# A change to a kernel

A Trainium2 kernel in raw Bass. Each change is traced through the code before it is run; then its result is given, and at the end why.

## The inputs

From the reference program:

~~~python
kernel_name = 'mk_cond_seq_d2_seqx_r4_8fc394'
~~~

The reference program's inputs, by name, type and shape:

~~~text
x: float32 [64, 64, 256]
cond_1024: float32 [64, 256]
mask_BxS_bf0: bool [64, 64]
L0_cond_w_adaln1: float32 [512, 256]
L0_cond_b_adaln1: float32 [512]
L0_cond_w_adaln2: float32 [512, 256]
L0_cond_b_adaln2: float32 [512]
L0_cond_wq: float32 [256, 256]
L0_cond_bq: float32 [256]
L0_cond_wk: float32 [256, 256]
L0_cond_bk: float32 [256]
L0_cond_wv: float32 [256, 256]
L0_cond_bv: float32 [256]
L0_cond_wo: float32 [256, 256]
L0_cond_bo: float32 [256]
L0_cond_w1: float32 [1024, 256]
L0_cond_b1: float32 [1024]
L0_cond_w2: float32 [256, 1024]
L0_cond_b2: float32 [256]
L1_cond_Wc: float32 [256, 1536]
L1_cond_bc: float32 [1536]
L1_cond_Wq: float32 [256, 256]
L1_cond_bq: float32 [256]
L1_cond_Wk: float32 [256, 256]
L1_cond_bk: float32 [256]
L1_cond_Wv: float32 [256, 256]
L1_cond_bv: float32 [256]
L1_cond_Wo: float32 [256, 256]
L1_cond_bo: float32 [256]
L1_cond_W1: float32 [256, 1024]
L1_cond_b1: float32 [1024]
L1_cond_W2: float32 [1024, 256]
L1_cond_b2: float32 [256]
~~~

## The kernel

This version passes the check below. Parts that the changes do not touch are left out, as marked.

~~~python
from contextlib import ExitStack
import numpy as np
import concourse.bass as bass
from concourse import mybir
from concourse.alu_op_type import AluOpType as ALU
ACT = mybir.ActivationFunctionType
AX = mybir.AxisListType
F32 = mybir.dt.float32
F32R = mybir.dt.float32r
U8 = mybir.dt.uint8
P = 128
B, S, H = 64, 64, 256
NH = 16
HD = H // NH
MLP = 1024
EPS = 1e-5
GB = 4
G = GB * S
T = G // P
C = H // P
NG = B // GB
HC = MLP // P
HP = HC // 2
ROUNDS = NG // 2 - 1
HT = 4
RT = 2
PAIR = 2 * (HD + 1)
NPAIR = NH // 2
# ... lines 29 to 37 left out
COLS, NCOLS = {}, 0
# ... lines 39 to 43 left out
class Unit:
    def __init__(self, r, c):
        self.static = isinstance(r, int)
        self.index = 4 * r + c
        self.layer = c % 4 // 2
        self.stream = c % 2
        self.turn = r + c // 4
        self.group = 2 * r + 2 * (c // 4) + c % 2
def build(nc, x, cond_t, mask, pieces, cols, rows, ident_in, out):
    ctx = ExitStack()
    with ctx:
        def sb(name, shape, dt=F32):
            return ctx.enter_context(nc.sbuf_tensor(name, shape, dt))
# ... lines 57 to 63 left out
        wvo = [[sb(f"wvo{l}{h}", [P, C, 2 * H], F32R) for h in ("hi", "lo")] for l in range(2)]
        w1 = [[sb(f"w1{l}{h}", [P, 2, C, MLP // 2], F32R) for h in ("hi", "lo")] for l in range(2)]
        w2 = [[sb(f"w2{l}{h}", [P, HC, H], F32R) for h in ("hi", "lo")] for l in range(2)]
        ring = sb("ring", [P, RING, PIECE])
        ident = sb("ident", [P, P])
        col = sb("col", [P, NCOLS])
        row = sb("row", [P, len(ROWS), H])
        mask8 = sb("mask8", [P, NG * T, S], U8)
# ... lines 72 to 77 stand in the diff
        xres = [sb(f"xres{s}", [P, T, H]) for s in "AB"]
        xout = sb("xout", [P, T, H])
        gate_rows = xout[0:B, :, :]
        part = [sb(f"part{w}", [P, T, H]) for w in range(2)]
        gate = [sb(f"gate{w}", [P, T, H]) for w in range(2)]
# ... lines 83 to 87 left out
        mod = [sb(f"mod{w}", [P, C, G]) for w in range(2)]
        nrm = [[sb(f"nrm{w}{h}", [P, C, G], F32R) for h in ("hi", "lo")] for w in range(2)]
        maskf = sb("maskf", [P, T, S])
        qt = sb("qt", [P, C, G])
        kt = sb("kt", [P, C, G])
        kheads = sb("kheads", [P, C, HT, G])
        vt = sb("vt", [P, T, H])
        vswap = sb("vswap", [P, T, H])
        vpairs = sb("vpairs", [P, GB, NPAIR, PAIR])
        prob = sb("prob", [P, T, RT, C * HT, S])
        top = sb("top", [P, T, RT, C * HT])
        probt = sb("probt", [P, T, RT, 4, P])
        inv = sb("inv", [P, T, NH])
        yn = sb("yn", [P, T, H])
        yt = [sb(f"yt{h}", [P, C, G], F32R) for h in ("hi", "lo")]
        hid = sb("hid", [P, 2, 2, G])
        ht = [sb(f"ht{h}", [P, HC, G], F32R) for h in ("hi", "lo")]
# ... lines 105 to 123 stand in the diff
                eng.wait_ge(s[name], per * (u.index - back) + k)
        def await_group(eng, name, u, back=0, per=1, k=1):
            if not u.static or u.group >= back:
                eng.wait_ge(s[name], per * (u.group - back) + k)
        def await_alone(eng, name, u, back=0, per=1, k=1):
            if not u.static or u.index >= back:
                eng.wait_ge(s[name], per * (u.index - back) + k)
# ... lines 131 to 149 stand in the diff
            return ap.bitcast(F32)
        def split_parts(name):
            kind, l = name[:2], int(name[2])
            if kind == "qk":
                return [w[:, :, :].rearrange("p c n -> p (c n)") for w in wqk[l]]
            if kind == "vo":
                return [w[:, :, :].rearrange("p c n -> p (c n)") for w in wvo[l]]
            part_no = "ab".index(name[3])
# ... lines 158 to 161 left out
        def await_piece(eng, name):
            n = PIECES.index(name)
            eng.wait_ge(s[f"piece_in{n % RING}"], 16 * (n // RING) + 16)
        def staged(name):
            return ring[:, PIECES.index(name) % RING, :]
        def run_slots(eng, slot):
# ... lines 168 to 170 left out
            with eng.Fori(1, ROUNDS) as i:
                for q in range(1, 5):
                    slot(Unit(i, q), Unit(i, q - 1), Unit(i, q + 1))
            for q in range(1, 4):
                slot(Unit(ROUNDS, q), Unit(ROUNDS, q - 1), Unit(ROUNDS, q + 1) if q < 3 else None)
            slot(None, Unit(ROUNDS, 3), None)
        block = ctx.enter_context(nc.Block())
        @block.sync
        def _(sp):
# ... lines 180 to 186 stand in the diff
                for half in range(2):
                    sp.dma_start(gate[w][64 * half:64 * half + 64, :, :],
                                 gates_g[u.group, w, half].partition_broadcast(64)).then_inc(s[f"gate_in{w}"], 16)
            def load_piece(n):
                if n >= RING:
                    old = PIECES[n - RING]
                    if old in ADAPTIVE:
                        sp.wait_ge(s["ada_mm"], ADAPTIVE.index(old) + 1)
                    else:
                        sp.wait_ge(s["w_hi"], SPLIT.index(old) + 1)
                        sp.wait_ge(s["w_lo"], SPLIT.index(old) + 1)
                sp.dma_start(ring[:, n % RING, :], pieces[n]).then_inc(s[f"piece_in{n % RING}"], 16)
            load_x(Unit(0, 0))
            sp.dma_start(ident[:, :], ident_in).then_inc(s["const_in"], 16)
            sp.dma_start(cond[:, :, :], cond_t.rearrange("(c p) b -> p c b", p=P)).then_inc(s["const_in"], 16)
            sp.dma_start(col[:, :], cols).then_inc(s["const_in"], 16)
            load_piece(0)
            load_piece(1)
            sp.dma_start(row[:, :, :], rows.partition_broadcast(P)).then_inc(s["const_in"], 16)
# ... lines 206 to 212 left out
            sp.wait_ge(s["ada_read"], ADA_READS)
            sp.dma_start(gates_dram.rearrange("w b f -> b w f"), gate_rows[:, :, :]).then_inc(s["gate_out"], 16)
            sp.wait_ge(s["gate_out"], 16)
            def swap_values(u):
                await_unit(sp, "v_done", u)
                await_unit(sp, "vpairs_done", u, back=1, per=4, k=4)
                for half in range(2):
                    sp.dma_start(vswap[64 * half:64 * half + 64, :, :], vt[64 - 64 * half:128 - 64 * half, :, :])\
                      .then_inc(s["v_swapped"], 16)
            def slot(a, m, nx):
                if a is not None:
                    swap_values(a)
                if m is not None and m.layer == 1:
                    load_gate(1, m)
# ... lines 227 to 233 stand in the diff
                    if q in (2, 3):
                        load_x(Unit(i, q + 2))
                    slot(Unit(i, q), Unit(i, q - 1), Unit(i, q + 1))
            slot(Unit(0, 0), None, Unit(0, 1))
            round_(0)
            with sp.Fori(1, ROUNDS) as i:
# ... lines 240 to 243 left out
            sp.wait_ge(s["out_stored"], 16 * NG)
        @block.tensor
        def _(pe):
            def product(o, n_k, lhs, rhs, moving=False, lo_wait=None):
                for k in range(n_k):
                    for weight in range(2):
                        pair = (weight, 0) if moving else (0, weight)
                        pe.matmul(o, lhs(k, pair[0]), rhs(k, pair[1]), start=(k == 0 and weight == 0), stop=False)
                if lo_wait is not None:
                    lo_wait()
# ... lines 254 to 259 stand in the diff
                    for c in range(C):
                        mm = pe.transpose(bk[:, c * G + t * P:c * G + (t + 1) * P],
                                          src[:, t, c * P:(c + 1) * P], ident[:, :])
                return mm
            def turn_norm0(u):
                await_unit(pe, "xn0", u, per=T, k=T)
                turn(xn[0], b_turn).then_inc(s["turned0"], 1)
            def adaptive(name):
                n = ADAPTIVE.index(name)
                await_piece(pe, name)
                if n:
                    pe.wait_ge(s["ada_read"], sum(READS[:n]))
# ... lines 272 to 275 left out
                for j in FEATURE_CHUNKS[name]:
                    for k in range(C):
                        mm = pe.matmul(b_mlp[:, j * B:(j + 1) * B], w[:, k, j * P:(j + 1) * P], cc[:, k, :],
                                       start=(k == 0), stop=(k == C - 1))
                if name in GATE_COLUMNS:
                    a = GATE_COLUMNS[name]
                    for k in range(C):
                        mm = pe.matmul(b_mlp[0:B, 256:512], cc[:, k, :], w[:, k, a:a + H],
                                       start=(k == 0), stop=(k == C - 1))
                mm.then_inc(s["ada_mm"], 1)
            def project(u):
                w, x_ = wqk[u.layer], nrm[0]
                await_unit(pe, "hi0", u)
                for which, name, free in ((1, "k_mm", "pt_dve"), (0, "q_mm", "pt_act")):
                    await_unit(pe, free, u, back=1, per=T, k=1)
                    for c in range(C):
                        a = which * H + c * P
                        mm = product(b_mix[which][:, c * G:(c + 1) * G], C, lambda k, h: w[h][:, k, a:a + P],
                                     lambda k, h: x_[h][:, k, :], moving=True,
                                     lo_wait=lambda: which == 1 and c == 0 and await_unit(pe, "lo0", u))
# ... lines 296 to 321 stand in the diff
            def hidden(u, a):
# ... lines 323 to 358 stand in the diff
                    mm.then_inc(s["pt_mm"], 1)
            def values(u, t):
                for r in range(RT):
                    if t == 0 and r == 0:
                        await_alone(pe, "vpairs_done", u, per=4, k=4)
                    await_alone(pe, ("pt_act", "pt_dve")[r], u, per=T, k=t + 1)
                    for q in range(4):
                        pair = 4 * (q // 2) + 2 * r + q % 2
                        for j in range(2):
                            mm = pe.matmul(b_y[t][64 * j:64 * j + 64, pair * PAIR:(pair + 1) * PAIR],
                                           probt[:, t, r, q, 64 * j:64 * j + 64], vpairs[:, 2 * t + j, pair, :],
                                           start=True, stop=True)
                mm.then_inc(s["pv_mm"], 1)
            def turn_y(u):
                await_unit(pe, "y_done", u, per=T, k=T)
# ... lines 374 to 384 stand in the diff
            def slot(a, m, nx):
                first = m is None
                if a is not None:
# ... lines 388 to 398 stand in the diff
                if first:
                    for name in ADAPTIVE[1:]:
                        adaptive(name)
                if a is not None:
                    turn_probs(a, m, 0)
# ... lines 404 to 416 stand in the diff
            run_slots(pe, slot)
        @block.scalar
        def _(act):
            def split_hi(name):
# ... lines 421 to 427 stand in the diff
                    await_unit(act, "v_mm", u, back=1)
                act.activation(nrm[w][0][:, :, :], mod[w][:, :, :], ACT.Copy).then_inc(s[f"hi{w}"], 1)
            act.wait_ge(s["const_in"], 16 * CONSTS)
            act.activation(silu_cond[:, :, :], cond[:, :, :], ACT.Silu).then_inc(s["silu"], 1)
            for name in PIECES[:EARLY]:
                if name in SPLIT:
                    split_hi(name)
            norm_hi(0, Unit(0, 0))
            def slot(a, m, nx):
                if a is not None:
                    for name, dst in (("k", kt), ("q", qt)):
                        await_unit(act, f"{name}_mm", a)
                        if name == "q":
                            await_unit(act, "score_mm", a, back=1, per=4, k=4)
                        else:
                            await_unit(act, "kheads_done", a, back=1, per=HT, k=HT)
                        for c in range(C):
                            act.activation(dst[:, c, :], b_mix["qk".index(name)][:, c * G:(c + 1) * G], ACT.Identity,
                                           bias=c_(f"b{name}{a.layer}", c)).then_inc(s[f"{name}_done"], 1)
                if m is not None:
                    norm_hi(1, m)
# ... lines 449 to 461 stand in the diff
                    for name in PIECES[EARLY:]:
                        if name in SPLIT:
                            split_hi(name)
                if a is not None:
                    for t in range(T):
                        for r in range(RT):
                            await_unit(act, "shifted", a, per=4, k=2 * t + r + 1)
                            act.activation(prob[:, t, r], prob[:, t, r], ACT.Exp, scale=SCORE_SCALE[a.layer])\
                               .then_inc(s["exp_done"], 1)
                    for t in range(T):
                        await_unit(act, "pt_mm", a, per=4, k=2 * t + 1)
                        await_unit(act, "pv_mm", a, back=1, per=T, k=T)
                        act.activation(probt[:, t, 0], b_pt[t][0][:, :].rearrange("p (q n) -> p q n", q=4), ACT.Copy)\
                           .then_inc(s["pt_act"], 1)
                    await_unit(act, "y_turned", a)
                    await_unit(act, "wo_mm", a, back=1)
# ... lines 478 to 483 stand in the diff
            def split_lo(name):
                dve.wait_ge(s["w_hi"], SPLIT.index(name) + 1)
                hi, lo = split_parts(name)
                dve.tensor_tensor(lo, staged(name), raw(hi), ALU.subtract).then_inc(s["w_lo"], 1)
            def adaptive(name):
                n = ADAPTIVE.index(name)
                dve.wait_ge(s["ada_mm"], n + 1)
                for j, (dst, chunk, plus) in FEATURE_TARGETS(name, scale, shift).items():
                    dve.tensor_scalar(dst[:, chunk, :], b_mlp[:, j * B:(j + 1) * B], c_(name, j), plus,
                                      ALU.add, ALU.add).then_inc(s["ada_read"], 1)
                if name in GATE_COLUMNS:
# ... lines 495 to 503 stand in the diff
                await_unit(dve, f"aggr{w}", u, per=T, k=T)
                dve.tensor_scalar(var_eps[w][:, :], moments[w][:, :, 1], EPS, None, ALU.add).then_inc(s[f"var{w}"], 1)
            def normed(w, u, src):
                await_unit(dve, f"rstd{w}", u)
                await_unit(dve, f"turned{w}", u, back=1)
                for t in range(T):
                    dve.tensor_scalar(xn[w][:, t, :], src[:, t, :], moments[w][:, t, 0:1], rstd[w][:, t:t + 1],
# ... lines 511 to 542 stand in the diff
                else:
                    await_unit(dve, "v_done", u)
                    await_unit(dve, "pv_mm", u, back=1, per=T, k=T)
                for odd in range(2):
                    half = slice(64 * odd, 64 * odd + 64)
# ... lines 548 to 555 stand in the diff
                    await_unit(dve, "score_mm", u, per=4, k=k)
                    await_unit(dve, "pt_mm", u, back=1, per=4, k=4)
                    if u.layer == 0:
                        dve.tensor_tensor(dst, src, maskf[:, t, :].unsqueeze(1).broadcast_to([P, C * HT, S]),
                                          ALU.add).then_inc(s["masked"], 1)
                        await_group(dve, "masked", u, per=4, k=k)
                        src = dst
                    dve.tensor_reduce(top[:, t, r, :], src, AX.X, ALU.max).then_inc(s["topped"], 1)
                    await_unit(dve, "topped", u, per=4, k=k)
                    dve.tensor_tensor(dst, src, top[:, t, r, :].unsqueeze(2).broadcast_to([P, C * HT, S]),
                                      ALU.subtract).then_inc(s["shifted"], 1)
            dve.memset(vpairs[:, :, :, :], 0.0).then_inc(s["dve_ready"], 1)
            dve.wait_ge(s["dve_ready"], 1)
            dve.memset(vpairs[0:64, :, :, HD:HD + 1], 1.0).then_inc(s["dve_ready"], 1)
            dve.memset(vpairs[64:128, :, :, PAIR - 1:PAIR], 1.0).then_inc(s["dve_ready"], 1)
# ... lines 571 to 584 stand in the diff
                    await_unit(dve, "score_mm", a, back=1, per=4, k=4)
# ... lines 586 to 611 stand in the diff
                            split_lo(name)
# ... lines 613 to 713 stand in the diff
ADA_READS = sum(READS)
CONSTS = 6
def FEATURE_TARGETS(name, scale, shift):
    one, none = (scale, 1.0), (shift, 0.0)
    parts = {"ada1": {0: (one, 0, 0), 2: (none, 0, 0)}, "ada2": {0: (one, 0, 1), 2: (none, 0, 1)},
             "c0": {0: (none, 1, 0), 2: (one, 1, 0)}, "c1": {2: (none, 1, 1)}, "c2": {0: (one, 1, 1)}}[name]
    return {j + c: (kind[0][l][w], c, kind[1]) for j, (kind, l, w) in parts.items() for c in range(C)}
# ... lines 721 to 759 left out
~~~

## The check

Each version is built for the chip and then run in the instruction-level simulator with its race detector on. The run must end, and the outputs must be finite and agree with the reference within bounds. A version can fail by a data race, a semaphore race, a deadlock, NaN or inf, wrong values, a read of memory that it has not written, or a refusal by the build. The simulator fills memory that was never written with NaN and refuses most reads of bytes that still belong to an earlier tile.

## Change 1, to the kernel above

~~~diff
--- before.py
+++ after.py
@@ -72,6 +72,7 @@
         cond = sb("cond", [P, C, B])
         silu_cond = sb("silu_cond", [P, C, B])
         minus_half = sb("minus_half", [P, T])
+        table_probe = sb("table_probe", [P, 1])
         scale = [[sb(f"scale{l}{w}", [P, C, B]) for w in range(2)] for l in range(2)]
         shift = [[sb(f"shift{l}{w}", [P, C, B]) for w in range(2)] for l in range(2)]
         xin = [sb(f"xin{s}", [P, T, H]) for s in "AB"]
@@ -105,19 +106,21 @@
         b_turn = bank("b_turn")
         b_mix = [bank("b_mix0"), bank("b_mix1")]
         b_score = [[bank(f"b_score{t}{r}") for r in range(RT)] for t in range(T)]
+        b_hid = b_mix + [b_turn, b_mix[0]]
         b_y = [b_score[t][0] for t in range(T)]
         b_wo = b_score[0][1]
         b_yt = b_score[1][1]
+        b_v = b_score[1][1]
         b_pt = [b_mix, [b_score[1][1], b_score[0][1]]]
         b_mlp = bank("b_mlp")
         names = """const_in xin_A xin_B gate_in0 gate_in1 gate_out out_stored piece_in0 piece_in1 piece_in2
             w_hi w_lo ada_mm ada_read pool_ready dve_ready silu
-            stat0 aggr0 var0 rstd0 xn0 turned0 scaled0 mod0 hi0 lo0
-            stat1 aggr1 var1 rstd1 xn1 turned1 scaled1 mod1 hi1 lo1
+            stat0 aggr0 var0 rstd0 xn0 turned0 mod0 hi0 lo0
+            stat1 aggr1 var1 rstd1 xn1 turned1 mod1 hi1 lo1 gelu_table
             q_mm k_mm v_mm q_done k_done kheads_done v_done v_swapped vpairs_done score_mm mask_ready masked topped shifted exp_done
             pt_mm pt_act pt_dve pv_mm inv_done y_done y_turned y_hi y_lo wo_mm
-            w1_mm h_f32 h_hi h_lo w2_mm
-            base0 sum0 gated0 res0 base1 sum1 gated1 res1""".split()
+            w1_mm h_f32 h_hi h_lo_pool h_lo_dve w2_mm
+            gate_bias0 base0 gated0 res0 gate_bias1 base1 gated1 res1""".split()
         s = {n: ctx.enter_context(nc.semaphore(f"s_{n}")) for n in names}
         def await_unit(eng, name, u, back=0, per=1, k=1):
             if not u.static or u.index >= back:
@@ -131,19 +134,12 @@
                 eng.nop(nofuse=True)
         def await_x(eng, u):
             eng.wait_ge(s["xin_" + "AB"[u.stream]], 16 * u.turn + 16)
-        def await_residual(eng, w, u):
-            if u.layer == 0:
-                await_unit(eng, f"sum{w}", u)
-            else:
-                await_group(eng, f"res{w}", u)
         def c_(name, j):
             return col[:, COLS[name][0] + j:COLS[name][0] + j + 1]
         def row_all(name):
             return row[:, ROWS.index(name), :].unsqueeze(1).broadcast_to([P, T, H])
-        def tokens(m, u):
-            return m[:, :, bass.ds(u.group * GB, GB)].unsqueeze(3).broadcast_to([P, C, GB, S])
-        def by_seq(ap):
-            return ap.rearrange("p c (b s) -> p c b s", b=GB)
+        def of_seq(m, u, c, b):
+            return m[:, c, bass.ds(u.group * GB + b, 1)]
         def by_chunk(bk):
             return bk[:, :].rearrange("p (c n) -> p c n", c=2)
         def raw(ap):
@@ -180,7 +176,7 @@
             def load_x(u):
                 if not u.static or u.turn >= 1:
                     sp.wait_ge(s["xn0"], T * (u.index - 4) + T)
-                    sp.wait_ge(s["base0"], u.group - 2 + 1)
+                    sp.wait_ge(s["base0"], u.index - 4 + 1)
                 sp.dma_start(xin[u.stream][:, :, :], x_g[u.group]).then_inc(s["xin_" + "AB"[u.stream]], 16)
             def load_gate(w, u):
                 await_group(sp, f"gated{w}", u, back=1)
@@ -227,7 +223,7 @@
                 if a is not None and a.layer == 1:
                     load_gate(0, a)
                 if m is not None and m.layer == 1:
-                    await_group(sp, "res1", m)
+                    await_unit(sp, "res1", m)
                     sp.dma_start(out_g[m.group], xout[:, :, :]).then_inc(s["out_stored"], 16)
             def round_(i):
                 for q in range(1, 5):
@@ -254,6 +250,19 @@
                 for k in range(n_k):
                     mm = pe.matmul(o, lhs(k, 0 if moving else 1), rhs(k, 1 if moving else 0), start=False,
                                    stop=(k == n_k - 1))
+                return mm
+            def out_products(bk, n_k, x_, w, cols_, hi_wait, lo_wait):
+                for t in range(T):
+                    for k in range(n_k):
+                        hi_wait(t, k)
+                        for weight in range(2):
+                            pe.matmul(bk[:, t * H:(t + 1) * H], x_[0][:, k, t * P:(t + 1) * P], w[weight][:, k, cols_],
+                                      start=(k == 0 and weight == 0), stop=False)
+                lo_wait()
+                for t in range(T):
+                    for k in range(n_k):
+                        mm = pe.matmul(bk[:, t * H:(t + 1) * H], x_[1][:, k, t * P:(t + 1) * P], w[0][:, k, cols_],
+                                       start=False, stop=(k == n_k - 1))
                 return mm
             def turn(src, bk):
                 for t in range(T):
@@ -296,26 +305,28 @@
                     mm.then_inc(s[name], 1)
                 if u.static and u.index == 0:
                     pe.wait_ge(s["w_lo"], SPLIT.index("vo0") + 1)
-                await_unit(pe, "q_done", u, per=C, k=C)
+                await_unit(pe, "y_lo", u, back=1)
                 for t in range(T):
-                    mm = product(b_mix[0][:, t * H:(t + 1) * H], C, lambda k, h: x_[h][:, k, t * P:(t + 1) * P],
+                    mm = product(b_v[:, t * H:(t + 1) * H], C, lambda k, h: x_[h][:, k, t * P:(t + 1) * P],
                                  lambda k, h: wvo[u.layer][h][:, k, 0:H])
                 mm.then_inc(s["v_mm"], 1)
-            def scores(u, t):
-                for r in range(RT):
-                    if t == 0 and r == 0:
-                        await_alone(pe, "kheads_done", u, per=HT, k=HT)
-                    if r == 0:
-                        await_alone(pe, "y_done", u, back=1, per=T, k=t + 1)
-                    else:
-                        await_alone(pe, ("sum0", "y_lo")[t], u, back=1)
-                    rows_ = slice(64 * r, 64 * r + 64)
-                    for c in range(C):
-                        for j in range(2):
-                            b = slice((2 * t + j) * S, (2 * t + j + 1) * S)
-                            mm = pe.matmul(b_score[t][r][64 * j:64 * j + 64, c * HT * S:(c + 1) * HT * S],
-                                           qt[rows_, c, b], kheads[rows_, c, :, b], start=True, stop=True)
-                    mm.then_inc(s["score_mm"], 1)
+            def scores(u, t, r):
+                if t == 0 and r == 0:
+                    await_alone(pe, "kheads_done", u, per=HT, k=HT)
+                    await_alone(pe, "q_done", u, per=C, k=C)
+                if r == 0:
+                    await_alone(pe, "y_done", u, back=1, per=T, k=t + 1)
+                elif t == 0:
+                    await_alone(pe, "res0", u, back=1)
+                else:
+                    await_alone(pe, "v_done", u)
+                rows_ = slice(64 * r, 64 * r + 64)
+                for c in range(C):
+                    for j in range(2):
+                        b = slice((2 * t + j) * S, (2 * t + j + 1) * S)
+                        mm = pe.matmul(b_score[t][r][64 * j:64 * j + 64, c * HT * S:(c + 1) * HT * S],
+                                       qt[rows_, c, b], kheads[rows_, c, :, b], start=True, stop=True)
+                mm.then_inc(s["score_mm"], 1)
             def turn_norm1(u):
                 await_unit(pe, "xn1", u, per=T, k=T)
                 turn(xn[1], b_turn).then_inc(s["turned1"], 1)
@@ -323,36 +334,37 @@
                 w = w1[u.layer]
                 await_unit(pe, "hi1", u)
                 for jp in range(HP):
-                    if jp >= 2:
-                        await_unit(pe, "h_hi", u, per=HC, k=2 * (jp - 1))
+                    if jp == 3:
+                        await_unit(pe, "h_hi", u, per=HC, k=2)
+                    elif jp == 2:
+                        await_unit(pe, "mod1", u, per=C * GB, k=C * GB)
                     elif a is not None:
-                        await_unit(pe, ("v_done", "k_done")[jp], a, per=(1, C)[jp], k=(1, C)[jp])
+                        await_unit(pe, ("q_done", "k_done")[jp], a, per=C, k=C)
                     else:
                         await_unit(pe, ("pt_act", "pt_dve")[jp], u, per=T, k=1)
                     for e in range(2):
                         j = 2 * jp + e
                         hc = slice(j % 4 * P, j % 4 * P + P)
-                        mm = product(b_mix[jp % 2][:, e * G:(e + 1) * G],
+                        mm = product(b_hid[jp][:, e * G:(e + 1) * G],
                                      C, lambda k, h: w[h][:, j // 4, k, hc], lambda k, h: nrm[1][h][:, k, :],
                                      moving=True, lo_wait=lambda: j == 0 and await_unit(pe, "lo1", u))
                     mm.then_inc(s["w1_mm"], 1)
             def mlp_out(u):
-                await_unit(pe, "sum1", u, back=1)
-                def hidden_hi(k, h):
-                    if t == 0 and h == 0 and k % 2 == 0:
+                await_unit(pe, "res1", u, back=1)
+                def hidden_hi(t, k):
+                    if t == 0 and k % 2 == 0:
                         await_unit(pe, "h_hi", u, per=HC, k=k + 2)
-                    return ht[h][:, k, t * P:(t + 1) * P]
-                for t in range(T):
-                    mm = product(b_mlp[:, t * H:(t + 1) * H], HC, hidden_hi, lambda k, h: w2[u.layer][h][:, k, :],
-                                 lo_wait=lambda: t == 0 and await_unit(pe, "h_lo", u, per=HP, k=HP))
-                mm.then_inc(s["w2_mm"], 1)
+                def hidden_lo():
+                    await_unit(pe, "h_lo_pool", u, per=HP // 2, k=HP // 2)
+                    await_unit(pe, "h_lo_dve", u, per=HP // 2, k=HP // 2)
+                out_products(b_mlp, HC, ht, w2[u.layer], slice(0, H), hidden_hi, hidden_lo).then_inc(s["w2_mm"], 1)
             def turn_probs(u, m, t):
                 for r in range(RT):
                     await_unit(pe, "exp_done", u, per=4, k=r + 1 if t == 0 else 4)
                     if t == 0 and m is not None:
-                        await_unit(pe, "h_hi", m, per=HC, k=2 * (2 + r + 1))
+                        await_unit(pe, "h_hi", m, per=HC, k=(8, 4)[r])
                     elif t == 0:
-                        await_unit(pe, ("v_done", "k_done")[r], u, per=(1, C)[r], k=(1, C)[r])
+                        await_unit(pe, ("q_done", "k_done")[r], u, per=C, k=C)
                     for q in range(4):
                         mm = pe.transpose(b_pt[t][r][:, q * P:(q + 1) * P],
                                           prob[:, t, r, 2 * q:2 * q + 2, :].rearrange("p h k -> p (h k)"), ident[:, :])
@@ -374,11 +386,8 @@
                 turn(yn, b_yt).then_inc(s["y_turned"], 1)
             def attention_out(u):
                 await_unit(pe, "y_hi", u)
-                for t in range(T):
-                    mm = product(b_wo[:, t * H:(t + 1) * H], C, lambda k, h: yt[h][:, k, t * P:(t + 1) * P],
-                                 lambda k, h: wvo[u.layer][h][:, k, H:2 * H],
-                                 lo_wait=lambda: t == 0 and await_unit(pe, "y_lo", u))
-                mm.then_inc(s["wo_mm"], 1)
+                out_products(b_wo, C, yt, wvo[u.layer], slice(H, 2 * H), lambda t, k: None,
+                             lambda: await_unit(pe, "y_lo", u)).then_inc(s["wo_mm"], 1)
             pe.wait_ge(s["const_in"], 16 * CONSTS)
             turn_norm0(Unit(0, 0))
             adaptive("ada1")
@@ -388,11 +397,13 @@
                     if first:
                         pe.wait_ge(s["w_lo"], SPLIT.index("qk0") + 1)
                     project(a)
+                    scores(a, 0, 0)
                 if m is not None:
                     turn_norm1(m)
                 if a is not None:
-                    scores(a, 0)
-                    scores(a, 1)
+                    scores(a, 0, 1)
+                    scores(a, 1, 0)
+                    scores(a, 1, 1)
                 if m is not None:
                     hidden(m, a)
                     mlp_out(m)
@@ -404,13 +415,13 @@
                     turn_probs(a, m, 1)
                     values(a, 0)
                     values(a, 1)
-                    turn_y(a)
                     if nx is not None:
                         if m is None:
-                            await_unit(pe, "scaled0", a)
+                            await_unit(pe, "mod0", a, per=C * GB, k=C * GB)
                         else:
-                            await_unit(pe, "scaled1", m)
+                            await_unit(pe, "h_hi", m, per=HC, k=6)
                         turn_norm0(nx)
+                    turn_y(a)
                     attention_out(a)
                 if first:
                     pe.wait_ge(s["w_lo"], len(SPLIT))
@@ -421,7 +432,7 @@
                 await_piece(act, name)
                 act.activation(split_parts(name)[0], staged(name), ACT.Copy).then_inc(s["w_hi"], 1)
             def norm_hi(w, u):
-                await_unit(act, f"mod{w}", u)
+                await_unit(act, f"mod{w}", u, per=C * GB, k=C * GB)
                 if w == 1:
                     await_unit(act, "w1_mm", u, back=1, per=HP, k=HP)
                 else:
@@ -449,13 +460,14 @@
                     await_unit(act, "w2_mm", m, back=1)
                     for jp in range(HP):
                         await_unit(act, "w1_mm", m, per=HP, k=jp + 1)
+                        taken = ("h_lo_pool", "h_lo_dve")[jp % 2]
                         if jp >= 2:
-                            await_unit(act, "h_lo", m, per=HP, k=jp - 1)
+                            await_unit(act, taken, m, per=HP // 2, k=1)
                         else:
-                            await_unit(act, "h_lo", m, back=1, per=HP, k=HP)
+                            await_unit(act, taken, m, back=1, per=HP // 2, k=HP // 2)
                         for e in range(2):
                             j = 2 * jp + e
-                            src, bias = b_mix[jp % 2][:, e * G:(e + 1) * G], c_(f"b1{m.layer}", j)
+                            src, bias = b_hid[jp][:, e * G:(e + 1) * G], c_(f"b1{m.layer}", j)
                             act.activation(hid[:, jp % 2, e, :], src, ACT.Gelu, bias=bias).then_inc(s["h_f32"], 1)
                             act.activation(ht[0][:, j, :], src, ACT.Gelu, bias=bias).then_inc(s["h_hi"], 1)
                 else:
@@ -478,6 +490,8 @@
                     act.activation(yt[0][:, :, :], by_chunk(b_yt), ACT.Copy).then_inc(s["y_hi"], 1)
                     if nx is not None:
                         norm_hi(0, nx)
+                    await_unit(act, "gelu_table", a, back=1)
+                    act.activation(table_probe[:, :], col[:, 0:1], ACT.Gelu).then_inc(s["gelu_table"], 1)
             run_slots(act, slot)
         @block.vector
         def _(dve):
@@ -495,9 +509,10 @@
                     w = 0 if name == "c1" else 1
                     dve.tensor_tensor(gate_rows[:, w, :], b_mlp[0:B, 256:512], row[0:B, ROWS.index(f"bg{w}"), :],
                                       ALU.add).then_inc(s["ada_read"], 1)
-            def moments_of(w, u, src):
+            def stats_of(w, u, src):
                 for t in range(T):
                     dve.bn_stats(stats[w][:, t, :], src[:, t, :]).then_inc(s[f"stat{w}"], 1)
+            def variance_of(w, u):
                 await_alone(dve, f"stat{w}", u, per=T, k=T)
                 for t in range(T):
                     dve.bn_aggr(moments[w][:, t, :], stats[w][:, t, :]).then_inc(s[f"aggr{w}"], 1)
@@ -511,32 +526,35 @@
                                       ALU.subtract, ALU.mult).then_inc(s[f"xn{w}"], 1)
             def source(u):
                 return xin[u.stream] if u.layer == 0 else xres[u.stream]
-            def times_scale(w, u):
+            def modulate(w, u):
                 await_unit(dve, f"turned{w}", u)
                 await_unit(dve, f"lo{w}", u, back=1)
-                dve.tensor_tensor(by_seq(mod[w][:, :, :]), by_seq(by_chunk(b_turn)), tokens(scale[u.layer][w], u),
-                                  ALU.mult).then_inc(s[f"scaled{w}"], 1)
+                for c in range(C):
+                    for b in range(GB):
+                        at = slice(b * S, (b + 1) * S)
+                        dve.tensor_scalar(mod[w][:, c, at], by_chunk(b_turn)[:, c, at], of_seq(scale[u.layer][w], u, c, b),
+                                          of_seq(shift[u.layer][w], u, c, b), ALU.mult, ALU.add)\
+                           .then_inc(s[f"mod{w}"], 1)
             def norm_lo(w, u):
                 await_unit(dve, f"hi{w}", u)
                 dve.tensor_tensor(nrm[w][1][:, :, :], mod[w][:, :, :], raw(nrm[w][0][:, :, :]), ALU.subtract)\
                    .then_inc(s[f"lo{w}"], 1)
-            def take_product(w, u, bk, bias):
+            def residual(w, u, bk):
                 await_unit(dve, ("wo_mm", "w2_mm")[w], u)
-                if u.layer == 0:
-                    await_group(dve, f"base{w}", u)
-                    dve.tensor_tensor(xres[u.stream][:, :, :], by_chunk(bk), part[w][:, :, :], ALU.add)\
-                       .then_inc(s[f"sum{w}"], 1)
-                    return
-                dve.tensor_tensor(part[w][:, :, :], by_chunk(bk), row_all(bias), ALU.add).then_inc(s[f"sum{w}"], 1)
-            def add_gated(w, u):
-                if u.layer == 0:
-                    return
-                await_group(dve, f"gated{w}", u)
-                if w == 1 and not (u.static and u.group == 0):
-                    dve.wait_ge(s["out_stored"], 16 * u.group)
-                dst = xres[u.stream] if w == 0 else xout
-                dve.tensor_tensor(dst[:, :, :], xres[u.stream][:, :, :], part[w][:, :, :], ALU.add)\
-                   .then_inc(s[f"res{w}"], 1)
+                last = w == 1 and u.layer == 1
+                dst = (xout if last else xres[u.stream])[:, :, :]
+                product = by_chunk(bk)
+                if u.layer == 1:
+                    dve.wait_ge(s[f"gate_in{w}"], 32 * u.group + 32)
+                    if last and not (u.static and u.group == 0):
+                        dve.wait_ge(s["out_stored"], 16 * u.group)
+                    await_unit(dve, f"base{w}", u)
+                    dve.tensor_tensor(dst, product, gate[w][:, :, :], ALU.mult).then_inc(s[f"gated{w}"], 1)
+                    await_group(dve, f"gated{w}", u)
+                    product = dst
+                else:
+                    await_unit(dve, f"base{w}", u)
+                dve.tensor_tensor(dst, product, part[w][:, :, :], ALU.add).then_inc(s[f"res{w}"], 1)
             def pair_values(u, swapped):
                 if swapped:
                     await_unit(dve, "v_swapped", u, per=32, k=32)
@@ -548,8 +566,8 @@
                     src = (vt, vswap)[swapped][half, :, :].rearrange("p t (n o d) -> p t n o d", n=NPAIR, o=2)
                     dve.tensor_copy(vpairs[half, odd ^ swapped:GB:2, :, odd * (HD + 1):odd * (HD + 1) + HD],
                                     src[:, :, :, odd, :]).then_inc(s["vpairs_done"], 1)
-            def softmax(u, t):
-                for r in range(RT):
+            def softmax(u, t, rs=range(RT)):
+                for r in rs:
                     k = 2 * t + r + 1
                     src = b_score[t][r][:, :].rearrange("p (h k) -> p h k", h=C * HT)
                     dst = prob[:, t, r]
@@ -571,14 +589,21 @@
             dve.wait_ge(s["dve_ready"], 3)
             dve.wait_ge(s["const_in"], 16 * CONSTS)
             await_x(dve, Unit(0, 0))
-            moments_of(0, Unit(0, 0), xin[0])
+            stats_of(0, Unit(0, 0), xin[0])
+            variance_of(0, Unit(0, 0))
             normed(0, Unit(0, 0), xin[0])
             adaptive("ada1")
             dve.wait_ge(s["ada_read"], READS[0])
-            times_scale(0, Unit(0, 0))
+            modulate(0, Unit(0, 0))
             split_lo("qk0")
             split_lo("vo0")
             norm_lo(0, Unit(0, 0))
+            def lo_of_hidden(jp, u):
+                await_unit(dve, "h_hi", u, per=HC, k=2 * jp + 2)
+                if jp == 1:
+                    await_unit(dve, "w2_mm", u, back=1)
+                dve.tensor_tensor(ht[1][:, 2 * jp:2 * jp + 2, :], hid[:, jp % 2], raw(ht[0][:, 2 * jp:2 * jp + 2, :]),
+                                  ALU.subtract).then_inc(s["h_lo_dve"], 1)
             def slot(a, m, nx):
                 if a is not None:
                     await_unit(dve, "k_done", a, per=C, k=C)
@@ -586,26 +611,35 @@
                     for j in range(HT):
                         dve.tensor_scalar(kheads[:, :, j, :], kt[:, :, :], c_("head", j), None, ALU.mult)\
                            .then_inc(s["kheads_done"], 1)
+                if m is not None:
+                    normed(1, m, xres[m.stream])
+                if a is not None:
                     await_unit(dve, "v_mm", a)
                     await_unit(dve, "vpairs_done", a, back=1, per=4, k=4)
-                    dve.tensor_tensor(vt[:, :, :], by_chunk(b_mix[0]), row_all(f"bv{a.layer}"), ALU.add)\
+                    dve.tensor_tensor(vt[:, :, :], by_chunk(b_v), row_all(f"bv{a.layer}"), ALU.add)\
                        .then_inc(s["v_done"], 1)
+                if m is not None:
+                    modulate(1, m)
+                if a is not None:
                     pair_values(a, 0)
-                if m is not None:
-                    times_scale(1, m)
-                if a is not None:
                     if a.layer == 0:
                         await_group(dve, "masked", a, back=1, per=4, k=4)
                         dve.tensor_scalar(maskf[:, :, :], mask8[:, bass.ds(a.group * T, T), :], -BIG, BIG,
                                           ALU.mult, ALU.mult).then_inc(s["mask_ready"], 1)
                         await_group(dve, "mask_ready", a)
+                if m is not None:
+                    norm_lo(1, m)
+                if a is not None:
                     softmax(a, 0)
-                if m is not None:
-                    norm_lo(1, m)
-                if a is not None:
-                    softmax(a, 1)
-                if m is not None:
-                    take_product(1, m, b_mlp, f"b2{m.layer}")
+                    softmax(a, 1, [0])
+                if m is not None:
+                    lo_of_hidden(1, m)
+                if a is not None:
+                    softmax(a, 1, [1])
+                    pair_values(a, 1)
+                if m is not None:
+                    lo_of_hidden(3, m)
+                    residual(1, m, b_mlp)
                 else:
                     for name in PIECES[3:]:
                         if name in SPLIT:
@@ -613,101 +647,88 @@
                         else:
                             adaptive(name)
                     dve.wait_ge(s["ada_read"], ADA_READS)
-                if a is not None:
-                    pair_values(a, 1)
-                    for t in range(T):
-                        await_unit(dve, "pt_mm", a, per=4, k=2 * t + 2)
-                        await_unit(dve, "pv_mm", a, back=1, per=T, k=T)
-                        dve.tensor_copy(probt[:, t, 1], b_pt[t][1][:, :].rearrange("p (q n) -> p q n", q=4))\
-                           .then_inc(s["pt_dve"], 1)
-                if m is not None:
-                    add_gated(1, m)
+                def take_probs(t):
+                    await_unit(dve, "pt_mm", a, per=4, k=2 * t + 2)
+                    await_unit(dve, "pv_mm", a, back=1, per=T, k=T)
+                    dve.tensor_copy(probt[:, t, 1], b_pt[t][1][:, :].rearrange("p (q n) -> p q n", q=4))\
+                       .then_inc(s["pt_dve"], 1)
+                def take_y(t):
+                    sums = b_y[t][:, 0:NPAIR * PAIR].rearrange("p (h n) -> p h n", h=NH)
+                    await_unit(dve, "pv_mm", a, per=T, k=t + 1)
+                    dve.reciprocal(inv[:, t, :], sums[:, :, HD]).then_inc(s["inv_done"], 1)
+                    await_unit(dve, "inv_done", a, per=T, k=t + 1)
+                    await_unit(dve, "y_turned", a, back=1)
+                    dve.tensor_tensor(yn[:, t, :].rearrange("p (h d) -> p h d", h=NH), sums[:, :, 0:HD],
+                                      inv[:, t, :].unsqueeze(2).broadcast_to([P, NH, HD]), ALU.mult)\
+                       .then_inc(s["y_done"], 1)
+                if a is None:
+                    return
+                take_probs(0)
                 if nx is not None:
                     if nx.layer == 0:
                         await_x(dve, nx)
                     else:
-                        await_residual(dve, 1, m)
-                    moments_of(0, nx, source(nx))
-                if a is not None:
-                    for t in range(T):
-                        sums = b_y[t][:, 0:NPAIR * PAIR].rearrange("p (h n) -> p h n", h=NH)
-                        await_unit(dve, "pv_mm", a, per=T, k=t + 1)
-                        dve.reciprocal(inv[:, t, :], sums[:, :, HD]).then_inc(s["inv_done"], 1)
-                        await_unit(dve, "inv_done", a, per=T, k=t + 1)
-                        await_unit(dve, "y_turned", a, back=1)
-                        dve.tensor_tensor(yn[:, t, :].rearrange("p (h d) -> p h d", h=NH), sums[:, :, 0:HD],
-                                          inv[:, t, :].unsqueeze(2).broadcast_to([P, NH, HD]), ALU.mult)\
-                           .then_inc(s["y_done"], 1)
-                        if t == 0 and nx is not None:
-                            normed(0, nx, source(nx))
-                    if nx is not None:
-                        times_scale(0, nx)
-                    await_unit(dve, "y_hi", a)
-                    dve.tensor_tensor(yt[1][:, :, :], by_chunk(b_yt), raw(yt[0][:, :, :]), ALU.subtract)\
-                       .then_inc(s["y_lo"], 1)
-                    if nx is not None:
-                        norm_lo(0, nx)
-                    take_product(0, a, b_wo, f"bo{a.layer}")
-                    add_gated(0, a)
-                    await_residual(dve, 0, a)
-                    moments_of(1, a, xres[a.stream])
-                    normed(1, a, xres[a.stream])
+                        await_unit(dve, "res1", m)
+                    stats_of(0, nx, source(nx))
+                take_probs(1)
+                if nx is not None:
+                    variance_of(0, nx)
+                take_y(0)
+                if nx is not None:
+                    normed(0, nx, source(nx))
+                take_y(1)
+                if nx is not None:
+                    modulate(0, nx)
+                await_unit(dve, "y_hi", a)
+                dve.tensor_tensor(yt[1][:, :, :], by_chunk(b_yt), raw(yt[0][:, :, :]), ALU.subtract)\
+                   .then_inc(s["y_lo"], 1)
+                if nx is not None:
+                    norm_lo(0, nx)
+                residual(0, a, b_wo)
+                await_unit(dve, "res0", a)
+                stats_of(1, a, xres[a.stream])
+                variance_of(1, a)
             run_slots(dve, slot)
         @block.gpsimd
         def _(pool):
             def inverse_root(w, u):
                 await_unit(pool, f"var{w}", u)
                 pool.tensor_tensor(rstd[w][:, :], var_eps[w][:, :], minus_half[:, :], ALU.pow).then_inc(s[f"rstd{w}"], 1)
-            def plus_shift(w, u):
-                await_unit(pool, f"scaled{w}", u)
-                pool.tensor_tensor(by_seq(mod[w][:, :, :]), by_seq(mod[w][:, :, :]), tokens(shift[u.layer][w], u),
-                                   ALU.add).then_inc(s[f"mod{w}"], 1)
-            def base(w, u, src, bias):
-                pool.tensor_tensor(part[w][:, :, :], src[:, :, :], row_all(bias), ALU.add).then_inc(s[f"base{w}"], 1)
-            def gated(w, u):
-                await_unit(pool, f"sum{w}", u)
-                pool.wait_ge(s[f"gate_in{w}"], 32 * u.group + 32)
-                pool.tensor_tensor(part[w][:, :, :], part[w][:, :, :], gate[w][:, :, :], ALU.mult)\
-                    .then_inc(s[f"gated{w}"], 1)
+            def base(w, u, src):
+                await_unit(pool, f"res{w}", u, back=1)
+                bias = row_all(ROW_OF[w] + str(u.layer))
+                if u.layer == 1:
+                    pool.wait_ge(s[f"gate_in{w}"], 32 * u.group + 32)
+                    pool.tensor_tensor(part[w][:, :, :], gate[w][:, :, :], bias, ALU.mult).then_inc(s[f"gate_bias{w}"], 1)
+                    await_group(pool, f"gate_bias{w}", u)
+                    bias = part[w][:, :, :]
+                pool.tensor_tensor(part[w][:, :, :], src[:, :, :], bias, ALU.add).then_inc(s[f"base{w}"], 1)
             pool.memset(minus_half[:, :], -0.5).then_inc(s["pool_ready"], 1)
             pool.wait_ge(s["pool_ready"], 1)
             inverse_root(0, Unit(0, 0))
             pool.wait_ge(s["const_in"], 16 * CONSTS)
-            pool.wait_ge(s["ada_read"], READS[0])
-            plus_shift(0, Unit(0, 0))
             def slot(a, m, nx):
-                if a is not None and a.layer == 0:
-                    await_x(pool, a)
-                    if m is not None:
-                        await_residual(pool, 0, m)
-                    base(0, a, xin[a.stream], "bo0")
-                if m is not None:
-                    if m.layer == 0:
-                        await_unit(pool, "sum0", m)
-                        if m.stream == 1:
-                            await_unit(pool, "sum1", m, back=1)
-                        elif not m.static or m.group > 0:
-                            pool.wait_ge(s["res1"], m.group)
-                        base(1, m, xres[m.stream], "b20")
-                    plus_shift(1, m)
-                    for jp in range(HP):
+                if m is not None:
+                    inverse_root(1, m)
+                if a is not None:
+                    if a.layer == 0:
+                        await_x(pool, a)
+                    else:
+                        await_unit(pool, "res1", a, back=2)
+                    base(0, a, xin[a.stream] if a.layer == 0 else xres[a.stream])
+                if m is not None:
+                    await_unit(pool, "res0", m)
+                    base(1, m, xres[m.stream])
+                    for jp in (0, 2):
                         await_unit(pool, "h_hi", m, per=HC, k=2 * jp + 2)
                         if jp == 0:
                             await_unit(pool, "w2_mm", m, back=1)
                         pool.tensor_tensor(ht[1][:, 2 * jp:2 * jp + 2, :], hid[:, jp % 2], raw(ht[0][:, 2 * jp:2 * jp + 2, :]),
-                                           ALU.subtract).then_inc(s["h_lo"], 1)
-                    if m.layer == 1:
-                        gated(1, m)
+                                           ALU.subtract).then_inc(s["h_lo_pool"], 1)
                 if nx is not None:
                     inverse_root(0, nx)
-                    if m is None:
-                        pool.wait_ge(s["ada_read"], ADA_READS)
-                    plus_shift(0, nx)
-                if a is not None:
-                    if a.layer == 1:
-                        gated(0, a)
-                    inverse_root(1, a)
             run_slots(pool, slot)
+ROW_OF = ("bo", "b2")
 FEATURE_CHUNKS = {"ada1": range(4), "ada2": range(4), "c0": range(4), "c1": (2, 3), "c2": (0, 1)}
 GATE_COLUMNS = {"c1": 0, "c2": H}
 READS = [len(FEATURE_CHUNKS[n]) + (n in GATE_COLUMNS) for n in ADAPTIVE]
~~~

### Trace

1. Hunks in order.
 - table_probe: new [P,1] SBUF tensor.
 - Banks and names: b_hid and b_v alias existing banks; `h_lo` splits into h_lo_pool and h_lo_dve; scaled0/1 and sum0/1 go; gate_bias0/1 and gelu_table come.
 - Helpers: await_residual, tokens and by_seq go; of_seq comes.
 - sync: load_x waits on base0 by unit index; the output store waits on res1 by unit.
 - tensor: out_products is new and serves mlp_out and attention_out; v goes to b_v; scores is split per r; hidden uses b_hid; turn_norm0 precedes turn_y.
 - scalar: mod waits count C*GB; hid waits alternate; a Gelu probe is added.
 - vector: modulate, residual, lo_of_hidden; the slot is reordered and pair_values(a, 1) moves.
 - gpsimd: base for every unit, plus-shift and gated removed, only jp 0 and 2 kept. ROW_OF is added.

2. Banks. b_turn, two b_mix, four b_score and b_mlp make 8, which is all of PSUM at 2 KiB each. Does b_v in b_score[1][1] collide? Its earlier user is b_yt, read by `y_hi` on ACT and then by `y_lo` on DVE, which waits y_hi. The tensor engine does `await_unit(pe, "y_lo", u, back=1)` before v, and scores(a, 1, 1) waits `v_done`. Closed by those two waits.

3. b_hid is [b_mix0, b_mix1, b_turn, b_mix0]. jp=0 waits q_done, jp=1 waits k_done, jp=2 waits mod1 at 8 per unit (C*GB = 2*4), which follows DVE's reads of b_turn. jp=3 waits h_hi 2, ACT's reads of the jp=0 data. turn_probs waits h_hi 8 for b_mix0 and 4 for b_mix1; turn_norm0(nx) waits h_hi 6, the end of jp=2. All match.

4. hid halves. HP = 4, so each h_lo semaphore rises by 2 a unit. ACT jp=2 waits h_lo_pool k=1 (pool's jp=0) and jp=3 waits h_lo_dve k=1 (DVE's jp=1). jp=0 and jp=1 wait the earlier unit's 2. These agree.

5. residual and base. For layer 1, part = gate*bias, then xres + part; dst = product*gate, then + part. That is the gated sum with bias. The pool waits gate_in and gate_bias; DVE waits base before writing xres, so the pool's read is over. load_gate waits `gated` of the earlier group, which follows base and so the pool's gate read. base0 now counts units, and load_x asks for u.index - 4 + 1, the same stream's layer-0 unit. No fault here.

6. modulate reads scale and shift as [P,1] scalars for C*GB = 8 pieces. For Unit(0,0), `dve.wait_ge(s["ada_read"], READS[0])` stands before it, and that unit needs only ada1 (layer 0, w 0). For later units the `ADA_READS` wait in the first slot stands before modulate. The writers come first.

7. Table probe: col is loaded under const_in, ACT waits gelu_table of the earlier unit before rewriting table_probe, and nothing reads it. Harmless.

8. out_products, with both outputs in one 512-column bank (T*H = 2*256). First loop, t=0: the matmul at k=0, weight 0 has start=True, and the others accumulate in columns 0..255. Then t=1 begins with start=True. Does that touch t=0? The Trainium skill's PSUM page says a first matmul clears the written-bits over the whole 2 KiB bank on the quadrants it writes, not only its own columns. Columns 0..255 therefore have clear bits. The second loop, t=0, k=0 with start=False overwrites them with the low-part product, and the high sums are lost. The older `product` finished each t before the next start. On a chip this would give finite wrong values for the first token tile of both the attention output and the MLP output, if the run gets that far.

9. Does the run reach a finished attention_out? Take the first slot, a = Unit(0,0), m = None, nx = Unit(0,1). DVE runs kheads, skips normed, waits v_mm, writes vt (v_done = 1), runs pair_values(a, 0), the mask, softmax(a, 0) and softmax(a, 1, [0]). It then runs
 `softmax(a, 1, [1])`
 `pair_values(a, 1)`
 and only afterwards the `else` branch:
 `for name in PIECES[3:]:` with split_lo or adaptive, then `dve.wait_ge(s["ada_read"], ADA_READS)`.

10. pair_values(a, 1) begins with `await_unit(dve, "v_swapped", u, per=32, k=32)`. Unit(0,0) is static with index 0 and back is 0, so the test `u.index >= back` holds and DVE waits for v_swapped >= 32.

11. Who increments v_swapped? In the printed lines only swap_values does, by two DMAs of 16. swap_values is called in the sync engine's slot, first by `slot(Unit(0, 0), None, Unit(0, 1))`. Above its definition in the same program stand
 `sp.wait_ge(s["ada_read"], ADA_READS)`
 and `sp.wait_ge(s["gate_out"], 16)`.
 Lines 206-212 are left out, but they precede the definition of swap_values, so they cannot call it.

12. Can ada_read reach ADA_READS while DVE waits? READS by name: ada1 4, ada2 4, c0 4, c1 2+1 = 3, c2 2+1 = 3, so the sum is 18. Increments come from DVE's adaptive(). Before the slot DVE runs only adaptive("ada1"), giving 4. The other 14 come from the `else` loop, after pair_values(a, 1). On DVE's in-order queue that loop cannot overtake the waiting instruction. ada_read stays at 4.

13. The cycle: DVE waits v_swapped >= 32; sync issues the swaps only after ada_read >= 18; DVE raises ada_read from 4 to 18 only after the v_swapped wait. In the old order softmax(a, 1) was followed by the `else` block and pair_values(a, 1) came after it, so ada_read reached 18 first. In later slots m is not None and sync is past its ADA_READS wait, so the order is harmless there. The first slot alone closes the ring, and no schedule avoids it.

14. Other engines: the tensor engine in this slot runs adaptive(name) for ADAPTIVE[1:], where `pe.wait_ge(s["ada_read"], sum(READS[:n]))` lets ada2 through at 4 and stops c0 at 8. It stalls before turn_probs, values, turn_y and attention_out, so the fault of step 8 is not reached.

15. Weighing. The ring of steps 9-13 is certain and sits in the first slot, ahead of the first out_products call. The bank-clearing fault of step 8 would on its own be wrong values on a chip but lies beyond the stall. The forecast is a deadlock among vector, sync and tensor, on v_swapped and ada_read.

Verdict before the run: it deadlocks (chance of passing: 2 in 100).

### Result

The version deadlocked.

~~~text
DeadlockException: Deadlock detected!
simulate(): machine quiescent with 31 timeline(s) still parked — deadlock:
  core 0 I-3763: parked on SemWait { wait: SyncWait { sync_type: semaphore, id: 108, ant_name: Some("s_piece_in1"), wait_mode: sem_ge_imm, wait_value: Some(48), wait_reg: None }, receive_overhead_ns: 8 }
  core 0 I-399: parked on SemWait { wait: SyncWait { sync_type: semaphore, id: 109, ant_name: Some("s_piece_in2"), wait_mode: sem_ge_imm, wait_value: Some(48), wait_reg: None }, receive_overhead_ns: 12 }
  core 0 I-4658: parked on SemWait { wait: SyncWait { sync_type: semaphore, id: 143, ant_name: Some("s_v_swapped"), wait_mode: sem_ge_imm, wait_value: Some(32), wait_reg: None }, receive_overhead_ns: 7 }
[cut]
~~~

## Why change 1 failed

Another version passed the same check. Against the failing version:

~~~diff
--- before.py
+++ after.py
@@ -175,8 +175,8 @@
         def _(sp):
             def load_x(u):
                 if not u.static or u.turn >= 1:
-                    sp.wait_ge(s["xn0"], T * (u.index - 4) + T)
-                    sp.wait_ge(s["base0"], u.index - 4 + 1)
+                    await_alone(sp, "xn0", u, back=4, per=T, k=T)
+                    await_alone(sp, "base0", u, back=4)
                 sp.dma_start(xin[u.stream][:, :, :], x_g[u.group]).then_inc(s["xin_" + "AB"[u.stream]], 16)
             def load_gate(w, u):
                 await_group(sp, f"gated{w}", u, back=1)
@@ -223,7 +223,7 @@
                 if a is not None and a.layer == 1:
                     load_gate(0, a)
                 if m is not None and m.layer == 1:
-                    await_unit(sp, "res1", m)
+                    await_alone(sp, "res1", m)
                     sp.dma_start(out_g[m.group], xout[:, :, :]).then_inc(s["out_stored"], 16)
             def round_(i):
                 for q in range(1, 5):
@@ -257,12 +257,12 @@
                         hi_wait(t, k)
                         for weight in range(2):
                             pe.matmul(bk[:, t * H:(t + 1) * H], x_[0][:, k, t * P:(t + 1) * P], w[weight][:, k, cols_],
-                                      start=(k == 0 and weight == 0), stop=False)
+                                      start=(t == 0 and k == 0 and weight == 0), stop=False)
                 lo_wait()
                 for t in range(T):
                     for k in range(n_k):
                         mm = pe.matmul(bk[:, t * H:(t + 1) * H], x_[1][:, k, t * P:(t + 1) * P], w[0][:, k, cols_],
-                                       start=False, stop=(k == n_k - 1))
+                                       start=False, stop=(t == T - 1 and k == n_k - 1))
                 return mm
             def turn(src, bk):
                 for t in range(T):
@@ -636,7 +636,8 @@
                     lo_of_hidden(1, m)
                 if a is not None:
                     softmax(a, 1, [1])
-                    pair_values(a, 1)
+                    if m is not None:
+                        pair_values(a, 1)
                 if m is not None:
                     lo_of_hidden(3, m)
                     residual(1, m, b_mlp)
@@ -647,6 +648,7 @@
                         else:
                             adaptive(name)
                     dve.wait_ge(s["ada_read"], ADA_READS)
+                    pair_values(a, 1)
                 def take_probs(t):
                     await_unit(dve, "pt_mm", a, per=4, k=2 * t + 2)
                     await_unit(dve, "pv_mm", a, back=1, per=T, k=T)
~~~

In the first slot (`m` is None) the vector engine meets `pair_values(a, 1)` right after `softmax(a, 1, [1])`. That call waits `v_swapped` at 32, the wait on which I-4658 is parked. Only `swap_values` raises `v_swapped` in the printed lines, by two DMAs of 16, and the sync engine reaches it only after `sp.wait_ge(s["ada_read"], ADA_READS)`, which is 18. The vector engine has raised `ada_read` to 4, by `adaptive("ada1")`; the other 14 come from the `else` loop over `PIECES[3:]`, behind its own wait. Sync and vector wait for each other on every schedule.

The two parked `piece_in` waits at 48 likely follow: `load_piece` frees ring places on `ada_mm`, `w_hi` and `w_lo`, which stop moving.

The repair makes the call conditional on `m is not None` and, for the first slot, puts it after `dve.wait_ge(s["ada_read"], ADA_READS)`. That cures the cycle.

The deciding rule, an in-order queue whose later increments cannot pass a blocked wait, comes from the code together with the Trainium skill's strict FIFO for VectorE; the message confirms the wait. A chip would hang too, since the semaphore values are the program's own.

The trace in hindsight. Steps 9 to 13 decided it, and the message shows the wait they named. The count 4 + 4 + 4 + 3 + 3 = 18, with 4 reached, holds.

Step 8 named a second fault, which no run of this version reached. The passing version does not have it: `start=(t == 0 and k == 0 and weight == 0)` clears the bank once per product. The wrong values it predicted are not run.

Step 5's "No fault here" passed the `base0` count correctly, but the passing version writes both waits of `load_x` with `await_alone`, at the same values; the result does not settle whether that edit was needed.

Step 11 touched left-out lines, but only to note that they precede the definition of `swap_values`. The stop that step 14 names for the tensor engine, `c0` on `ada_read` at 8, is not confirmed. In `adaptive` the call `await_piece(pe, name)` stands before that wait, and in the printed lines only the tensor and scalar engines wait on `piece_in`, so one of the two parked `piece_in` waits is likely the tensor engine's.

To carry over. When a block with a semaphore wait is moved earlier on an in-order engine, check in the first slot, where one unit is None, whether the increments that its producer waits for now stand behind it.
